# A change to a kernel

A Trainium2 kernel in raw Bass. Each change is traced through the code before it is run; then its result is given, and at the end why.

## The inputs

From the reference program:

~~~python
kernel_name = 'mk_flamingo_gated_d1_seqx_r8_1472a2'
~~~

The reference program's inputs, by name, type and shape:

~~~text
x: float32 [4, 256, 256]
ctx_2048: float32 [4, 1601, 256]
g_xattn: float32 [1]
g_ffn: float32 [1]
L0_xattn_Wq: float32 [256, 256]
L0_xattn_bq: float32 [256]
L0_xattn_Wkv: float32 [256, 512]
L0_xattn_bkv: float32 [512]
L0_xattn_Wp: float32 [256, 256]
L0_xattn_bp: float32 [256]
L0_ffn_router_w: float32 [64, 256]
L0_ffn_gate_up_proj: float32 [64, 128, 256]
L0_ffn_down_proj: float32 [64, 256, 64]
L0_ffn_shared_gate_w: float32 [64, 256]
L0_ffn_shared_up_w: float32 [64, 256]
L0_ffn_shared_down_w: float32 [256, 64]
L0_ffn_shared_expert_gate_w: float32 [1, 256]
~~~

## The kernel

This version passes the check below. Parts that the changes do not touch are left out, as marked.

~~~python
from contextlib import ExitStack
import concourse.bass as bass
from concourse import mybir
F32 = mybir.dt.float32
F32R = mybir.dt.float32r
BF16 = mybir.dt.bfloat16
U8 = mybir.dt.uint8
U32 = mybir.dt.uint32
ALU = mybir.AluOpType
ACT = mybir.ActivationFunctionType
AX = mybir.AxisListType
P = 128
D = 256
KD = D // P
H = 16
HD = D // H
NQ = 1024
QT = NQ // P
NK = 6404
KC = 512
NKC = NK // KC
TAIL = NK - NKC * KC
TAILW = TAIL // 4
VT = 4 * (NKC + 1)
PARTS = 3
QR = PARTS * HD
HP = 64
SC = 1024
SCS = [(a, min(SC, NK - a)) for a in range(0, NK, SC)]
NSC = len(SCS)
UNITS = H * QT
STEPS = UNITS // 2
WG = 4
E = 64
I = 64
EG = 4
NEG = E // EG
TOPK = 8
RW = E + 2
ROUND = 1.5 * 2.0 ** 23
LN255 = 5.541263545158426
LN_EPS = 1e-5
QMIN = 1e-8
def last_axis(ap, n):
    return ap.unsqueeze(len(ap.shape)).broadcast_to(list(ap.shape) + [n])
def middle_axis(ap, n):
    return ap.unsqueeze(1).broadcast_to([ap.shape[0], n, ap.shape[1]])
def product(nc, out, stationary, moving, start, stop, **kw):
    (a_hi, a_lo), (b_hi, b_lo) = stationary, moving
    nc.tensor.matmul(out, a_hi, b_hi, start=start, stop=False, **kw)
    nc.tensor.matmul(out, a_hi, b_lo, start=False, stop=False, **kw)
    return nc.tensor.matmul(out, a_lo, b_hi, start=False, stop=stop, **kw)
class Steps:
    def __init__(self, engine, sem, base=0):
        self.engine, self.sem, self.n, self.base = engine, sem, 0, base
    def then(self, instruction):
        instruction.then_inc(self.sem, 1)
        self.n += 1
        self.engine.wait_ge(self.sem, self.base + self.n)
LN_STEPS = 8
BEFORE_LN = 4
VAR_STEP = 3
def layernorm(nc, dve, steps, x, stats, mv, ln, out, root, ready):
    for t in range(QT):
        done = nc.vector.bn_stats(stats[:, t, :], x[:, t, :])
# ... lines 66 to 83 left out
def projections(nc, io, keep, scratch):
# ... lines 85 to 87 left out
    with ExitStack() as ctx:
        def sb(name, shape, dt=F32):
            return ctx.enter_context(nc.sbuf_tensor(name, shape, dt))
        def psum(name, shape, dt=F32):
            return ctx.enter_context(nc.psum_tensor(name, shape, dt))
        def sem(name):
            return ctx.enter_context(nc.semaphore(name))
# ... lines 95 to 114 left out
        turned = sb("turned", [P, 2, H // 2, KC], BF16)
# ... lines 116 to 157 left out
        LK = 5
        ctx_view = io["ctxT"].rearrange("(k p) n -> p k n", p=P)
        @block.sync
        def _(sp):
            for dst, src in ((x[:, :, :], io["x"].rearrange("(t p) d -> p t d", p=P)),
                             (ident[:, :], io["eye"]),
                             (bq[:, :], io["bq"].broadcast_to([P, D])),
                             (bkv[:, :], io["bkv"].broadcast_to([P, 2 * D])),
                             (wq[:, :, :], io["Wq"].rearrange("(k p) n -> p k n", p=P)),
                             (wkv[:, :, :], io["Wkv"].rearrange("(k p) n -> p k n", p=P))):
                sp.dma_start(dst, src).then_inc(loaded, 16)
            def load(c, par, width):
                sp.dma_start(ctxc[:, par, :, 0:width],
                             ctx_view[:, :, bass.ds(c * KC, width)]).then_inc(ctx_in[par], 16)
            def store(n, par, dram, at, width):
                sp.wait_ge(turned_taken, n + 1)
                for half in range(2):
                    dst = dram.rearrange("(g two) r n -> two r g n", two=2)[half]
                    sp.dma_start(dst[:, :, bass.ds(at, width)],
                                 turned[HP * half:HP * half + QR, par, :, 0:width]).then_inc(stored[par], 16)
            load(0, 0, KC)
            load(1, 1, KC)
            for r in range(2):
                store(r, r, qT_d, r * KC, KC)
            with sp.Fori(0, NKC // 2 - 1) as i:
                for par in range(2):
                    c = 2 * i + par
                    sp.wait_ge(v_ready, c + 1)
                    load(c + 2, par, KC)
                    store(c + 2, par, kT_d, c * KC, KC)
            sp.wait_ge(v_ready, NKC - 1)
            load(NKC, 0, TAIL)
            store(NKC, 0, kT_d, (NKC - 2) * KC, KC)
            store(NKC + 1, 1, kT_d, (NKC - 1) * KC, KC)
            store(NKC + 2, 0, kT_d, NKC * KC, TAIL)
            for n in range(4):
                sp.wait_ge(vint_ready, n + 1)
                sp.dma_start(v_d.rearrange("h p n -> p h n")[:, 4 * n:4 * n + 4, :],
                             vint[:, n % 2].rearrange("p h t d -> p h (t d)")).then_inc(v_stored[n % 2], 16)
            sp.wait_ge(stored[0], 32 * (NKC // 2 + 2))
            sp.wait_ge(stored[1], 32 * (NKC // 2 + 1))
            for b in range(2):
                sp.wait_ge(v_stored[b], 32)
        @block.gpsimd
        def _(pool):
            pool.memset(ones[:, :], 1.0).then_inc(consts, 1)
            pool.memset(parts[:, :, :, :, :].rearrange("p a b h n -> p (a b h n)").bitcast(U32), 0).then_inc(consts, 1)
            pool.memset(vf[:, VT - 4:VT, :], 0.0).then_inc(consts, 1)
            def residuals(c, par):
                pool.wait_ge(hi_done, c + 1)
                if not (isinstance(c, int) and c == 0):
                    pool.wait_ge(kparts, c)
                pool.tensor_tensor(kres[:, :, :].rearrange("p i (h e) -> p i h e", h=H),
                                   kq[:, par].rearrange("p i (h e) -> p i h e", h=H),
                                   parts[:, par, :, :, 0:HD], ALU.subtract).then_inc(res_done, 1)
                pool.wait_ge(mid_done, c + 1)
                pool.tensor_tensor(parts[:, par, :, :, 2 * HD:3 * HD],
                                   kres[:, :, :].rearrange("p i (h e) -> p i h e", h=H),
                                   parts[:, par, :, :, HD:2 * HD], ALU.subtract).then_inc(kparts, 1)
            residuals(0, 0)
            residuals(1, 1)
            with pool.Fori(1, NKC // 2) as i:
                for par in range(2):
                    residuals(2 * i + par, par)
            residuals(NKC, 0)
        @block.scalar
        def _(act):
            act.wait_ge(qsteps, VAR_STEP)
            nc.scalar.activation(ln[:, 1, :], ln[:, 0, :], ACT.Sqrt).then_inc(root, 1)
            for k in range(KD):
                act.wait_ge(hT_turned, k + 1)
                nc.scalar.copy(hT[:, k, :], ptf[:, k * NQ:(k + 1) * NQ]).then_inc(hT_ready, 1)
            def first_parts(c, par):
                act.wait_ge(kq_ready, c + 1)
                act.wait_ge(turned_ready, c + 1)
                nc.scalar.copy(parts[:, par, :, :, 0:HD],
                               kq[:, par].rearrange("p i (h e) -> p i h e", h=H)).then_inc(hi_done, 1)
            def second_parts(c, par):
                act.wait_ge(res_done, c + 1)
                nc.scalar.copy(parts[:, par, :, :, HD:2 * HD],
                               kres[:, :, :].rearrange("p i (h e) -> p i h e", h=H)).then_inc(mid_done, 1)
            def evacuate_item(n, par, uses):
                act.wait_ge(turned_ready, n + 1)
                if not (isinstance(uses, int) and uses == 0):
                    act.wait_ge(stored[par], 32 * uses)
                nc.scalar.copy(turned[:, par, :, :], pt[:, :, :]).then_inc(turned_taken, 1)
            evacuate_item(0, 0, 0)
            first_parts(0, 0)
            evacuate_item(1, 1, 0)
            second_parts(0, 0)
            first_parts(1, 1)
            evacuate_item(2, 0, 1)
            second_parts(1, 1)
            with act.Fori(1, NKC // 2) as i:
                first_parts(2 * i, 0)
                evacuate_item(2 * i + 1, 1, i)
                second_parts(2 * i, 0)
                first_parts(2 * i + 1, 1)
                evacuate_item(2 * i + 2, 0, i + 1)
                second_parts(2 * i + 1, 1)
            first_parts(NKC, 0)
            evacuate_item(NKC + 1, 1, NKC // 2)
            second_parts(NKC, 0)
            evacuate_item(NKC + 2, 0, NKC // 2 + 1)
        @block.tensor
        def _(pe):
            pe.wait_ge(h_ready, 1)
            for k in range(KD):
                for t in range(QT):
                    mm = nc.tensor.transpose(ptf[:, k * NQ + t * P:k * NQ + (t + 1) * P],
                                             h[:, t, k * P:(k + 1) * P], ident[:, :])
                mm.then_inc(hT_turned, 1)
            pe.wait_ge(hT_ready, KD)
            for t in range(QT):
                out = (pk if t < 4 else pv)[:, t % 4, :]
                for k in range(KD):
                    mm = nc.tensor.matmul(out, hT[:, k, t * P:(t + 1) * P], wq[:, k, :],
                                          start=(k == 0), stop=(k == KD - 1))
            mm.then_inc(q_ready, 1)
            def turn(n, par):
                if not (isinstance(n, int) and n == 0):
                    pe.wait_ge(turned_taken, n)
                for i in range(4):
                    for g in range(H // 2):
                        mm = nc.tensor.transpose(
                            pt[:, g, i * P:(i + 1) * P],
                            parts[:, par, i, 2 * g:2 * g + 2, :].rearrange("p a b -> p (a b)"), identb[:, :])
                mm.then_inc(turned_ready, 1)
            def project(c, par, width, loads):
                pe.wait_ge(ctx_in[par], 16 * loads)
                if isinstance(c, int) and c == 0:
                    pe.wait_ge(q_taken, 2)
                else:
                    pe.wait_ge(k_taken, c)
                for i in range(-(-width // P)):
                    m = min(P, width - i * P)
                    for k in range(KD):
                        mm = nc.tensor.matmul(pk[0:m, i, :], ctxc[:, par, k, i * P:i * P + m], wkv[:, k, 0:D],
                                              start=(k == 0), stop=(k == KD - 1))
                mm.then_inc(k_ready, 1)
                if not (isinstance(c, int) and c == 0):
                    pe.wait_ge(v_taken, c)
                for b in range(4):
                    for k in range(KD):
                        mm = nc.tensor.matmul(pv[0:width // 4, b, :], ctxc[:, par, k, b:width:4], wkv[:, k, D:2 * D],
                                              start=(k == 0), stop=(k == KD - 1))
                mm.then_inc(v_ready, 1)
            project(0, 0, KC, 1)
            for r in range(2):
                pe.wait_ge(qparts, r + 1)
                turn(r, r)
            project(1, 1, KC, 1)
            pe.wait_ge(kparts, 1)
            turn(2, 0)
            with pe.Fori(1, NKC // 2) as i:
                for par in range(2):
                    project(2 * i + par, par, KC, i + 1)
                    pe.wait_ge(kparts, 2 * i + par)
                    turn(2 * i + par + 1, 1 - par)
            project(NKC, 0, TAIL, NKC // 2 + 1)
            for c in (NKC - 1, NKC):
                pe.wait_ge(kparts, c + 1)
                turn(c + 2, c % 2)
            pe.wait_ge(vsteps, 1)
            for k in range(KD):
                mm = nc.tensor.transpose(pk[:, 0, k * P:(k + 1) * P], vmax[:, k * P:(k + 1) * P], ident[:, :])
            mm.then_inc(v_turned, 1)
            pe.wait_ge(v_diag, 1)
            mm = nc.tensor.matmul(pk[:, 2, :], ones[:, :], vdiag[:, :, :].rearrange("p k n -> p (k n)"),
                                  start=True, stop=True)
            mm.then_inc(v_bcast, 1)
        @block.vector
        def _(dve):
# ... lines 331 to 336 left out
            for r, bank in enumerate((pk, pv)):
# ... lines 338 to 340 left out
                q.then(nc.vector.tensor_reduce(amax[:, :], kf[:, :, :].rearrange("p i (h e) -> p (i h) e", e=HD),
                                               AX.X, ALU.max, apply_absolute_value=True))
                q.then(nc.vector.tensor_scalar(kscale[:, :], amax[:, :], 1.0 / 127.0, 4 * QMIN, ALU.mult, ALU.max))
                q.then(nc.vector.reciprocal(kinv[:, :], kscale[:, :]))
# ... lines 345 to 356 left out
            def quantise(c, par, rows):
# ... lines 358 to 363 left out
                k.then(nc.vector.tensor_reduce(amax[:, :], heads(kf[:, :, :]), AX.X, ALU.max,
                                               apply_absolute_value=True))
                k.then(nc.vector.tensor_scalar(kscale[:, :], amax[:, :], 1.0 / 127.0, QMIN, ALU.mult, ALU.max))
                k.then(nc.vector.reciprocal(kinv[:, :], kscale[:, :]))
                k.then(nc.vector.tensor_tensor(heads(kr[:, :, :]), heads(kf[:, :, :]), last_axis(kinv[:, :], HD),
                                               ALU.mult))
                k.then(nc.vector.tensor_scalar(kr[:, :, :], kr[:, :, :], ROUND, ROUND, ALU.add, ALU.subtract))
                if not (isinstance(c, int) and c < 2):
                    dve.wait_ge(res_done, c - 1)
                nc.vector.tensor_tensor(heads(kq[:, par]), heads(kr[:, :, :]), last_axis(kscale[:, :], HD),
                                        ALU.mult).then_inc(kq_ready, 1)
                dve.wait_ge(v_ready, c + 1)
                nc.vector.tensor_tensor(vf[0:rows, bass.ds(4 * c, 4), :], pv[0:rows, :, :],
                                        middle_axis(bkv[0:rows, D:2 * D], 4), ALU.add).then_inc(v_taken, 1)
            quantise(0, 0, P)
            quantise(1, 1, P)
            with dve.Fori(1, NKC // 2) as i:
                for par in range(2):
                    quantise(2 * i + par, par, P)
            quantise(NKC, 0, TAILW)
            v = Steps(dve, vsteps)
            dve.wait_ge(v_taken, NKC + 1)
            v.then(nc.vector.tensor_reduce(vmax[:, :], vf[:, :, :].rearrange("p t d -> p d t"), AX.X, ALU.max,
                                           apply_absolute_value=True))
            dve.wait_ge(v_turned, 1)
            v.then(nc.vector.tensor_reduce(vcol[:, :], pk[:, 0, :].rearrange("p (k n) -> p k n", k=KD), AX.X, ALU.max))
            for k in range(KD):
                done = nc.vector.tensor_scalar(vdiag[:, k, :], ident[:, :], vcol[:, k:k + 1], None, ALU.mult)
            done.then_inc(v_diag, 1)
            dve.wait_ge(v_bcast, 1)
            v.then(nc.vector.tensor_scalar(sv[:, :], pk[:, 2, :], 1.0 / 127.0, QMIN, ALU.mult, ALU.max))
            v.then(nc.vector.reciprocal(vinv[:, :], sv[:, :]))
            for n in range(4):
                cols = slice(4 * n * HD, 4 * (n + 1) * HD)
                v.then(nc.vector.tensor_tensor(vr[:, :, :], vf[:, :, cols], middle_axis(vinv[:, cols], VT), ALU.mult))
                if n >= 2:
                    dve.wait_ge(v_stored[n % 2], 16)
                for hh in range(4):
                    done = nc.vector.tensor_scalar(vint[:, n % 2, hh], vr[:, :, hh * HD:(hh + 1) * HD],
                                                   ROUND, ROUND, ALU.add, ALU.subtract)
                done.then_inc(vint_ready, 1)
                dve.wait_ge(vint_ready, n + 1)
def attention(nc, keep, scratch):
    ident, sq, o, sums = keep["ident"], keep["sq"], keep["o"], keep["sums"]
    kT_d, qT_d, v_d = scratch
    LAG_T, LAG_PV = 2, 4
    with ExitStack() as ctx:
        def sb(name, shape, dt=F32):
            return ctx.enter_context(nc.sbuf_tensor(name, shape, dt))
        def psum(name, shape, dt=F32):
            return ctx.enter_context(nc.psum_tensor(name, shape, dt))
        def sem(name):
            return ctx.enter_context(nc.semaphore(name))
        kT = sb("kT", [P, 2, NK], BF16)
        qT = sb("qT", [P, 2, 2 * P], BF16)
        v = sb("v_head", [P, 2, VT, HD], BF16)
        s = sb("s", [P, 2, NK])
        e8 = sb("e8", [P, 2, NK], U8)
        words = sb("words", [P, 2, NKC + 1, P], U32)
        pT = sb("pT", [P, 2, VT, P], BF16)
        smax = sb("smax", [P, 2, NSC])
        nmax = sb("nmax", [P, 2])
        bias = sb("bias", [P, 2])
        ps = psum("ps", [P, 2, SC])
        pw = psum("pw", [P, 3, KC])
        po = psum("po", [P, KC])
        heads_in = [sem("heads_in0"), sem("heads_in1")]
        v_in = [sem("v_in0"), sem("v_in1")]
        const = sem("const")
        scored = sem("scored")
        copied = sem("copied")
        bias_ready = sem("bias_ready")
        exped = sem("exped")
        turned = sem("turned")
        wordsd = sem("wordsd")
        unpacked = sem("unpacked")
        weighed = sem("weighed")
        o_taken = sem("o_taken")
        pool_passed = sem("pool_passed")
        max_ready = sem("max_ready")
        sqf = sq[:, :, :].rearrange("p s j -> p (s j)")
        block = ctx.enter_context(nc.Block())
        def first(n):
            return isinstance(n, int) and n < 2
        @block.sync
        def _(sp):
            def load_heads(st, par, head, group):
                if not first(st):
                    sp.wait_ge(scored, 2 * NSC * (st - 1))
                sp.dma_start(kT[0:QR, par, :],
                             kT_d[bass.ds(head, 1)].rearrange("o r n -> (o r) n")).then_inc(heads_in[par], 16)
                sp.dma_start(qT[0:QR, par, :],
                             qT_d[bass.ds(head, 1), :, bass.ds(group * 2 * P, 2 * P)]
                             .rearrange("o r n -> (o r) n")).then_inc(heads_in[par], 16)
            def load_v(st, par, head):
                if not first(st):
                    sp.wait_ge(weighed, 2 * (st - 1))
                sp.dma_start(v[:, par].rearrange("p t d -> p (t d)"),
                             v_d[bass.ds(head, 1)].rearrange("o p n -> (o p) n")).then_inc(v_in[par], 16)
            sp.wait_ge(const, 2)
            load_heads(0, 0, 0, 0)
            load_heads(1, 1, 1, 0)
            load_v(0, 0, 0)
            load_heads(2, 0, 2, 0)
            load_v(1, 1, 1)
            load_heads(3, 1, 3, 0)
            load_v(2, 0, 2)
            with sp.Fori(2, STEPS // 2) as i:
                group, hp = i // (H // 2), i % (H // 2)
                load_heads(2 * i, 0, 2 * hp, group)
                load_v(2 * i - 1, 1, (2 * hp + H - 1) % H)
                load_heads(2 * i + 1, 1, 2 * hp + 1, group)
                load_v(2 * i, 0, 2 * hp)
            load_v(STEPS - 1, 1, H - 1)
            for par in range(2):
                sp.wait_ge(heads_in[par], 32 * (STEPS // 2))
                sp.wait_ge(v_in[par], 16 * (STEPS // 2))
        @block.tensor
        def _(pe):
            def scores(u, par, j, early, c):
                a, w = SCS[c]
                n = NSC * u + c
                if not (early and u == 0 and c < 2):
                    pe.wait_ge(copied, n - 1)
                for b in range(a, a + w, KC):
                    m = min(KC, a + w - b)
                    mm = nc.tensor.matmul(ps[:, c_buf(par, j, c), b - a:b - a + m], qT[:, par, j * P:(j + 1) * P],
                                          kT[:, par, b:b + m], start=True, stop=True)
                mm.then_inc(scored, 1)
            def c_buf(par, j, c):
                return (NSC * j + c) % 2
            def turn(w_, j, g, early):
                if g == 0 and not early:
                    pe.wait_ge(wordsd, WG * w_)
                if g == 0:
                    pe.wait_ge(exped, w_ + 1)
                if g == WG - 1:
                    pe.wait_ge(wordsd, WG * w_ + 1)
                ew = e8[:, j, :].bitcast(F32)
                for t in range(4 * g, min(4 * g + 4, NKC + 1)):
                    m = min(P, NK // 4 - t * P)
                    mm = nc.tensor.transpose(pw[0:m, g % 3, (t % 4) * P:(t % 4 + 1) * P], ew[:, t * P:t * P + m],
                                             ident[:, :])
                mm.then_inc(turned, 1)
            def weigh(w_, par, j, g, early):
                if g == 0:
                    pe.wait_ge(v_in[par], vcount(w_))
                    if not (early and w_ == 0):
                        pe.wait_ge(o_taken, w_)
                pe.wait_ge(unpacked, WG * w_ + g + 1)
                last = min(16 * g + 16, VT)
                for t in range(16 * g, last):
                    m = min(P, NK // 4 - (t // 4) * P)
                    mm = nc.tensor.matmul(po[:, 0:HD], pT[0:m, j, t, :], v[0:m, par, t, :],
                                          start=(t == 0), stop=(t == VT - 1))
                if g == WG - 1:
                    mm.then_inc(weighed, 1)
            loads = [0]
            def vcount(w_):
                return loads[0]
            def unit(u, i, par, j, early):
                k = 2 * par + j
                t_on = not early or k >= LAG_T
                if j == 0:
                    pe.wait_ge(heads_in[par], 32 * (i + 1))
                for c in range(NSC):
                    scores(u, par, j, early, c)
                    if t_on and c in (1, 2, 3):
                        turn(u - LAG_T, j, c - 1, early and k == LAG_T)
                    if not early:
                        loads[0] = 16 * i
                        if c in (2, 3, 4, 5):
                            weigh(u - LAG_PV, par, j, c - 2, early_pv[0] and k == 0)
                if t_on:
                    turn(u - LAG_T, j, WG - 1, False)
            early_pv = [False]
            for k in range(4):
                unit(k, 0, k // 2, k % 2, True)
            early_pv[0] = True
            for k in range(4):
                unit(4 + k, 1, k // 2, k % 2, False)
            early_pv[0] = False
            with pe.Fori(2, UNITS // 4) as i:
                for k in range(4):
                    unit(4 * i + k, i, k // 2, k % 2, False)
            for k in range(4):
                u = UNITS + k
                loads[0] = 16 * (STEPS // 2)
                if k < LAG_T:
                    for g in range(3):
                        turn(u - LAG_T, k % 2, g, False)
                for g in range(WG):
                    weigh(u - LAG_PV, k // 2, k % 2, g, False)
                if k < LAG_T:
                    turn(u - LAG_T, k % 2, WG - 1, False)
        @block.scalar
        def _(act):
            def exp(u, j, early):
                act.wait_ge(bias_ready, u + 1)
                if not early:
                    act.wait_ge(turned, WG * (u - 1))
                nc.scalar.activation(e8[:, j, :], s[:, j, :], ACT.Exp, bias=bias[:, j:j + 1],
                                     scale=sqf[:, bass.ds(u, 1)], accum_out=sums[:, bass.ds(u, 1)]).then_inc(exped, 1)
            def take_words(w_, j, early):
                if not early:
                    act.wait_ge(unpacked, WG * (w_ - 1))
                for g in range(WG):
                    act.wait_ge(turned, WG * w_ + g + 1)
                    if g < WG - 1:
                        nc.scalar.copy(words[:, j, 4 * g:4 * g + 4, :].rearrange("p t q -> p (t q)"),
                                       pw[:, g, :].bitcast(U32)).then_inc(wordsd, 1)
                    else:
                        nc.scalar.copy(words[0:TAILW, j, NKC, :], pw[0:TAILW, 0, 0:P].bitcast(U32)).then_inc(wordsd, 1)
            exp(0, 0, True)
            exp(1, 1, True)
            take_words(0, 0, True)
            exp(2, 0, False)
            take_words(1, 1, True)
            exp(3, 1, False)
            with act.Fori(2, UNITS // 2) as i:
                for j in range(2):
                    take_words(2 * i + j - 2, j, False)
                    exp(2 * i + j, j, False)
            for j in range(2):
                take_words(UNITS - 2 + j, j, False)
        @block.gpsimd
        def _(pool):
            def unpack(w_, j, early):
                if not early:
                    pool.wait_ge(weighed, w_ - 1)
                for g in range(WG):
                    pool.wait_ge(wordsd, WG * w_ + g + 1)
                    pool.sem_inc(pool_passed, 1)
                    m, a, b = (P, 4 * g, 4 * g + 4) if g < WG - 1 else (TAILW, NKC, NKC + 1)
                    nc.gpsimd.tensor_scalar(
                        pT[0:m, j, 4 * a:4 * b, :].rearrange("p (t b) q -> p t b q", b=4),
                        words[0:m, j, a:b, :].bitcast(U8).rearrange("p t (q b) -> p t b q", b=4),
                        1.0, 0.0, ALU.mult, ALU.add).then_inc(unpacked, 1)
            unpack(0, 0, True)
            unpack(1, 1, True)
            with pool.Fori(1, UNITS // 2) as i:
                for j in range(2):
                    unpack(2 * i + j, j, False)
        @block.vector
        def _(dve):
            nc.vector.memset(kT[:, :, :].rearrange("p a n -> p (a n)").bitcast(U32), 0).then_inc(const, 1)
            nc.vector.memset(qT[:, :, :].rearrange("p a n -> p (a n)").bitcast(U32), 0).then_inc(const, 1)
            def take_o(w_):
                dve.wait_ge(weighed, w_ + 1)
                nc.vector.tensor_copy(o[:, bass.ds(w_ * HD, HD)], po[:, 0:HD]).then_inc(o_taken, 1)
            def unit(u, j, early):
                if not (early and u < 2):
                    dve.wait_ge(exped, u - 1)
                for c, (a, w) in enumerate(SCS):
                    dve.wait_ge(scored, NSC * u + c + 1)
                    nc.vector.tensor_scalar(s[:, j, a:a + w], ps[:, (NSC * j + c) % 2, 0:w], 1.0, None,
                                            ALU.mult, ALU.max, accum_out=smax[:, j, c:c + 1]).then_inc(copied, 1)
                    if c == 1 and not (early and u <= LAG_PV):
                        take_o(u - LAG_PV - 1)
                dve.wait_ge(copied, NSC * (u + 1))
                nc.vector.tensor_reduce(nmax[:, j:j + 1], smax[:, j, :], AX.X, ALU.max, negate=True).then_inc(max_ready, 1)
                dve.wait_ge(max_ready, u + 1)
                nc.vector.tensor_scalar(bias[:, j:j + 1], nmax[:, j:j + 1], sqf[:, bass.ds(u, 1)], LN255,
                                        ALU.mult, ALU.add).then_inc(bias_ready, 1)
            for u in range(6):
                unit(u, u % 2, True)
            with dve.Fori(3, UNITS // 2) as i:
                for j in range(2):
                    unit(2 * i + j, j, False)
            for w_ in range(UNITS - LAG_PV - 1, UNITS):
                take_o(w_)
def ffn(nc, io, keep):
    x, ident, sv, o, sums = keep["x"], keep["ident"], keep["sv"], keep["o"], keep["sums"]
    with ExitStack() as ctx:
        def sb(name, shape, dt=F32):
            return ctx.enter_context(nc.sbuf_tensor(name, shape, dt))
        def psum(name, shape, dt=F32):
            return ctx.enter_context(nc.psum_tensor(name, shape, dt))
        def sem(name):
            return ctx.enter_context(nc.semaphore(name))
        wp = sb("wp", [P, KD, D])
        bp = sb("bp", [P, D])
        gates = sb("gates", [P, 2])
        tgates = sb("tgates", [P, 2])
        rsum = sb("rsum", [P, UNITS])
        on = sb("on", [P, QT, D])
        xT = sb("xT", [P, KD, NQ])
        hT_hi = sb("hT_hi", [P, KD, NQ], F32R)
        hT_lo = sb("hT_lo", [P, KD, NQ], F32R)
        y = sb("y", [P, QT, D])
        stats = sb("stats2", [P, QT, 6])
        mv = sb("mv2", [P, QT, 2])
        ln = sb("ln2", [P, 4, QT])
        router = sb("router", [P, KD, RW])
        router_hi = sb("router_hi", [P, KD, RW], F32R)
        router_lo = sb("router_lo", [P, KD, RW], F32R)
        lmax = sb("lmax", [P, QT])
        probs = sb("probs", [P, QT, E])
        psums = sb("psums", [P, QT])
        top = sb("top", [P, QT, TOPK])
        rest = sb("rest", [P, QT, E])
        sig = sb("sig", [P, QT])
        share = sb("share", [P, QT, E + 1])
        PIECE, WP = 2 * EG * I, KD + 1
        weights = sb("weights", [P, 2, WP, PIECE])
        weights_hi = sb("weights_hi", [P, 2, WP, PIECE], F32R)
        weights_lo = sb("weights_lo", [P, 2, WP, PIECE], F32R)
        th = sb("th", [P, 2, EG * I])
        gl = sb("gl", [P, 2, EG * I])
        gu = sb("gu", [P, 2, EG * I])
        act_in = sb("act_in", [P, 2, EG * I])
        aT_hi = sb("aT_hi", [P, 2, 2 * P], F32R)
        aT_lo = sb("aT_lo", [P, 2, 2 * P], F32R)
        pacc = psum("pacc", [P, QT, D])
        pgu = psum("pgu", [P, 2, 2 * EG * I])
        pat = psum("pat", [P, 2, KC])
        wide = pacc[:, :, :].rearrange("p t d -> p (t d)")
        loaded = sem("loaded3")
        tanhs = sem("tanhs")
        steps = sem("steps3")
        o_ready = sem("o_ready")
        turned = sem("turned3")
# ... lines 686 to 711 left out
        NU = (NEG + 1) * QT
        LAG_T, LAG_D = 2, 3
        SPLIT_AT = (3, 4, 5)
        @block.sync
        def _(sp):
            for dst, src in ((wp[:, :, :], io["Wp"].rearrange("(k p) n -> p k n", p=P)),
                             (bp[:, :], io["bp"].broadcast_to([P, D])),
                             (gates[:, 0:1], io["g_xattn"].broadcast_to([P, 1])),
                             (gates[:, 1:2], io["g_ffn"].broadcast_to([P, 1])),
                             (router[:, :, :], io["router"].rearrange("(k p) n -> p k n", p=P))):
                sp.dma_start(dst, src).then_inc(loaded, 16)
            def load(g, par):
                sp.dma_start(weights[:, par, 0:KD, :], io["gate_up"][bass.ds(g, 1)].rearrange("o (k p) n -> p (o k) n", p=P))\
                  .then_inc(w_in[par], 16)
                sp.dma_start(weights[:, par, KD, :].rearrange("p (k n) -> p k n", k=2),
                             io["down"][bass.ds(g, 1)].rearrange("o (k p) n -> p (o k) n", p=P)).then_inc(w_in[par], 16)
            load(0, 0)
            load(1, 1)
            with sp.Fori(1, NEG // 2) as i:
                for par in range(2):
                    g = 2 * i + par
                    sp.wait_ge(w_split, WP * (g - 1))
                    load(g, par)
            sp.wait_ge(w_split, WP * (NEG - 1))
            sp.dma_start(weights[:, 0, 0:KD, 0:2 * I],
                         io["shared_gate_up"].rearrange("(k p) n -> p k n", p=P)).then_inc(w_in[0], 16)
            sp.dma_start(weights[0:I, 0, KD, 0:D], io["shared_down"]).then_inc(w_in[0], 16)
            out = io["out"].rearrange("(t p) d -> p t d", p=P)
            for half in range(2):
                sp.wait_ge(y_ready, half + 1)
                sp.dma_start(out[:, 4 * half:4 * half + 4, :], y[:, 4 * half:4 * half + 4, :]).then_inc(out_done, 16)
            sp.wait_ge(out_done, 32)
        @block.tensor
        def _(pe):
            def turn_rows(src):
                for k in range(KD):
                    for t in range(QT):
                        mm = nc.tensor.transpose(wide[:, k * NQ + t * P:k * NQ + (t + 1) * P],
                                                 src[:, t, k * P:(k + 1) * P], ident[:, :])
                    mm.then_inc(turned, 1)
# ... lines 752 to 755 left out
            for t in range(QT):
                for k in range(KD):
                    mm = nc.tensor.matmul(pacc[:, t, :], xT[:, k, t * P:(t + 1) * P], wp[:, k, :],
                                          start=(k == 0), stop=(k == KD - 1))
            mm.then_inc(proj, 1)
# ... lines 761 to 770 left out
            def gate_up(n, g, g_par, t, early, width=2 * EG * I):
                if t == 0:
                    pe.wait_ge(w_split, WP * g + KD)
                if not (early and n < 2):
                    pe.wait_ge(gu_done, n - 1)
                for k in range(KD):
                    mm = product(nc, pgu[:, t % 2, 0:width], [h[:, k, t * P:(t + 1) * P] for h in (hT_hi, hT_lo)],
                                 [w[:, g_par, k, 0:width] for w in (weights_hi, weights_lo)],
                                 start=(k == 0), stop=(k == KD - 1))
                mm.then_inc(gu_ready, 1)
            def turn(n, b, early, width=EG * I):
                pe.wait_ge(a_ready, n + 1)
                if not (early and n < 2):
                    pe.wait_ge(aT_ready, n - 1)
                for k in range(-(-width // P)):
                    m = min(P, width - k * P)
                    mm = nc.tensor.transpose(pat[0:m, b, k * P:(k + 1) * P], act_in[:, b, k * P:k * P + m], ident[:, :])
                mm.then_inc(a_turned, 1)
            def add(n, b, g, t, g_par, width=EG * I):
                if t == 0:
                    pe.wait_ge(w_split, WP * (g + 1))
                pe.wait_ge(aT_ready, n + 1)
                for k in range(-(-width // P)):
                    m = min(P, width - k * P)
                    mm = product(nc, pacc[:, t, :], [a[0:m, b, k * P:(k + 1) * P] for a in (aT_hi, aT_lo)],
                                 [w[0:m, g_par, KD, k * D:(k + 1) * D] for w in (weights_hi, weights_lo)],
                                 start=False, stop=False, skip_group_check=True)
                mm.then_inc(added, 1)
            def group(base, g, g_par, early, last=False):
                for t in range(QT):
                    n = base + t
                    gate_up(n, g, g_par, t, early, 2 * I if last else 2 * EG * I)
                    if not (early and n < LAG_T):
                        turn(n - LAG_T, t % 2, early, I if last and t >= LAG_T else EG * I)
                    if not (early and n < LAG_D):
                        same = t >= LAG_D
                        add(n - LAG_D, (t - LAG_D) % 2, g if same else g - 1, (t - LAG_D) % QT,
                            g_par if same else 1 - g_par, I if last and same else EG * I)
            pe.wait_ge(share_ready, 1)
            group(0, 0, 0, True)
            group(QT, 1, 1, False)
            with pe.Fori(1, NEG // 2) as i:
                for par in range(2):
                    group(2 * QT * i + QT * par, 2 * i + par, par, False)
            group(NEG * QT, NEG, 0, False, last=True)
            for t in range(LAG_D):
                n = NU + t
                if t < LAG_T:
                    turn(n - LAG_T, t % 2, False, I)
                add(n - LAG_D, (n - LAG_D) % 2, NEG, QT - LAG_D + t, 0, I)
        @block.scalar
        def _(act):
            act.wait_ge(loaded, 16 * 5)
            nc.scalar.activation(tgates[:, :], gates[:, :], ACT.Tanh).then_inc(tanhs, 1)
            def split_weights(g, par, piece):
                if piece == 0:
                    act.wait_ge(w_in[par], 32 * (g // 2 + 1))
                    if not (isinstance(g, int) and g < 2):
                        act.wait_ge(gu_ready, QT * (g - 1))
                if piece == KD and not (isinstance(g, int) and g < 2):
                    act.wait_ge(added, QT * (g - 1))
                nc.scalar.copy(weights_hi[:, par, piece, :], weights[:, par, piece, :]).then_inc(w_hi, 1)
            for k in range(KD):
                act.wait_ge(turned, k + 1)
                nc.scalar.copy(xT[:, k, :], wide[:, k * NQ:(k + 1) * NQ]).then_inc(xT_ready, 1)
            nc.scalar.copy(router_hi[:, :, :], router[:, :, :]).then_inc(router_split, 1)
            for g in range(2):
                for piece in range(WP):
                    split_weights(g, g, piece)
            act.wait_ge(steps, BEFORE_LN + VAR_STEP)
            nc.scalar.activation(ln[:, 1, :], ln[:, 0, :], ACT.Sqrt).then_inc(root, 1)
            for k in range(KD):
                act.wait_ge(turned, KD + k + 1)
                nc.scalar.copy(hT_hi[:, k, :], wide[:, k * NQ:(k + 1) * NQ]).then_inc(hT_high, 1)
            act.wait_ge(shifted, 1)
            nc.scalar.activation(probs[:, :, :], probs[:, :, :], ACT.Exp).then_inc(exped, 1)
            nc.scalar.activation(sig[:, :], sig[:, :], ACT.Tanh, scale=0.5).then_inc(exped, 1)
            def tanh(n, b, early, width=EG * I):
                act.wait_ge(gu_ready, n + 1)
                if not (early and n < 2):
                    act.wait_ge(gl_ready, n - 1)
                nc.scalar.activation(th[:, b, 0:width], pgu[:, b, 0:width], ACT.Tanh, scale=0.5).then_inc(th_ready, 1)
            def take(n, b, early, width=EG * I):
                act.wait_ge(a_turned, n + 1)
                if not (early and n < 2):
                    act.wait_ge(added, n - 1)
                m, w = (P, width) if width > P else (width, P)
                nc.scalar.copy(aT_hi[0:m, b, 0:w], pat[0:m, b, 0:w]).then_inc(aT_high, 1)
            def unit(n, g, par, t):
                tanh(n, t % 2, False)
                take(n - 2, t % 2, False)
                if t in SPLIT_AT:
                    split_weights(g + 1, 1 - par, SPLIT_AT.index(t))
            tanh(0, 0, True)
            tanh(1, 1, True)
            for n in range(2, 4):
                tanh(n, n % 2, False)
                take(n - 2, n % 2, True)
            for n in range(4, QT):
                tanh(n, n % 2, False)
                take(n - 2, n % 2, False)
            for t in range(QT):
                unit(QT + t, 1, 1, t)
            with act.Fori(1, NEG // 2) as i:
                for par in range(2):
                    for t in range(QT):
                        unit(2 * QT * i + QT * par + t, 2 * i + par, par, t)
            for n in range(NEG * QT, NU + 2):
                if n < NU:
                    tanh(n, n % 2, False, I)
                take(n - 2, n % 2, False, I if n - 2 >= NEG * QT else EG * I)
        @block.gpsimd
        def _(pool):
            def weigh(n, b, t, col, early, experts=EG):
                pool.wait_ge(gu_done, n + 1)
                if not (early and n < 2):
                    pool.wait_ge(a_turned, n - 1)
                w = experts * I
                nc.gpsimd.tensor_tensor(act_in[:, b, 0:w].rearrange("p (e i) -> p e i", e=experts),
                                        gu[:, b, 0:w].rearrange("p (e i) -> p e i", e=experts),
                                        last_axis(share[:, t, bass.ds(col, experts)], I), ALU.mult).then_inc(a_ready, 1)
            def rest_of(par, piece, g):
                pool.wait_ge(w_hi, WP * g + piece + 1)
                nc.gpsimd.tensor_tensor(weights_lo[:, par, piece, :], weights[:, par, piece, :],
                                        weights_hi[:, par, piece, :].bitcast(F32), ALU.subtract).then_inc(w_split, 1)
            def group(g, par, early=False):
                for t in range(QT):
                    weigh(QT * g + t, t % 2, t, EG * g, early)
                    if t in SPLIT_AT and not early:
                        rest_of(1 - par, SPLIT_AT.index(t), g + 1)
            for g in range(2):
                for piece in range(WP):
                    rest_of(g, piece, g)
            pool.wait_ge(share_ready, 1)
            group(0, 0, True)
            group(1, 1)
            with pool.Fori(1, NEG // 2) as i:
                for par in range(2):
                    group(2 * i + par, par)
            for t in range(QT):
                weigh(NEG * QT + t, t % 2, t, E, False, 1)
# ... lines 912 to 961 left out
            def times(n, b, early, width=EG * I):
                dve.wait_ge(th_ready, n + 1)
                if not (early and n < 1):
                    dve.wait_ge(gu_done, n)
                nc.vector.scalar_tensor_tensor(gl[:, b, 0:width], th[:, b, 0:width], 1.0, pgu[:, b, 0:width],
                                               ALU.add, ALU.mult).then_inc(gl_ready, 1)
                dve.wait_ge(gl_ready, n + 1)
                if not (early and n < 2):
                    dve.wait_ge(a_ready, n - 1)
                nc.vector.tensor_tensor(gu[:, b, 0:width], gl[:, b, 0:width], pgu[:, b, width:2 * width],
                                        ALU.mult).then_inc(gu_done, 1)
            def rest_of(n, b, early, width=EG * I):
                dve.wait_ge(aT_high, n + 1)
                if not (early and n < 2):
                    dve.wait_ge(added, n - 1)
                m, w = (P, width) if width > P else (width, P)
                nc.vector.tensor_tensor(aT_lo[0:m, b, 0:w], pat[0:m, b, 0:w], aT_hi[0:m, b, 0:w].bitcast(F32),
                                        ALU.subtract).then_inc(aT_ready, 1)
# ... lines 980 to 996 left out
def program(nc, io):
    with ExitStack() as ctx:
        def sb(name, shape, dt=F32):
            return ctx.enter_context(nc.sbuf_tensor(name, shape, dt))
# ... lines 1001 to 1008 left out
        scratch = (nc.dram_tensor("kT_parts", (H, QR, NK), BF16, kind="Internal").ap(),
                   nc.dram_tensor("qT_parts", (H, QR, NQ), BF16, kind="Internal").ap(),
                   nc.dram_tensor("v_ints", (H, P, VT * HD), BF16, kind="Internal").ap())
# ... lines 1012 to 1014 left out
def kernel(**inputs):
# ... lines 1016 to 1037 left out
    for name, a in arrays.items():
        feed[f"in_{name}"] = np.ascontiguousarray(a)
        io[name] = nc.dram_tensor(f"in_{name}", a.shape, mybir.dt.from_np(a.dtype), kind="ExternalInput").ap()
    io["out"] = nc.dram_tensor("out_x", (NQ, D), F32, kind="ExternalOutput").ap()
# ... lines 1042 to 1045 left out
~~~

## The check

Each version is built for the chip and then run in the instruction-level simulator with its race detector on. The run must end, and the outputs must be finite and agree with the reference within bounds. A version can fail by a data race, a semaphore race, a deadlock, NaN or inf, wrong values, a read of memory that it has not written, or a refusal by the build. The simulator fills memory that was never written with NaN and refuses most reads of bytes that still belong to an earlier tile.

## Change 1, to the kernel above

~~~diff
--- before.py
+++ after.py
@@ -406,7 +406,7 @@
 def attention(nc, keep, scratch):
     ident, sq, o, sums = keep["ident"], keep["sq"], keep["o"], keep["sums"]
     kT_d, qT_d, v_d = scratch
-    LAG_T, LAG_PV = 2, 4
+    LAG_T, LAG_PV = 2, 3
     with ExitStack() as ctx:
         def sb(name, shape, dt=F32):
             return ctx.enter_context(nc.sbuf_tensor(name, shape, dt))
@@ -432,6 +432,7 @@
         const = sem("const")
         scored = sem("scored")
         copied = sem("copied")
+        max_ready = sem("max_ready")
         bias_ready = sem("bias_ready")
         exped = sem("exped")
         turned = sem("turned")
@@ -440,7 +441,6 @@
         weighed = sem("weighed")
         o_taken = sem("o_taken")
         pool_passed = sem("pool_passed")
-        max_ready = sem("max_ready")
         sqf = sq[:, :, :].rearrange("p s j -> p (s j)")
         block = ctx.enter_context(nc.Block())
         def first(n):
@@ -485,77 +485,75 @@
                 n = NSC * u + c
                 if not (early and u == 0 and c < 2):
                     pe.wait_ge(copied, n - 1)
+                if c == 1 and not (early and u < LAG_T + 1):
+                    pe.wait_ge(wordsd, WG * (u - LAG_T))
                 for b in range(a, a + w, KC):
                     m = min(KC, a + w - b)
-                    mm = nc.tensor.matmul(ps[:, c_buf(par, j, c), b - a:b - a + m], qT[:, par, j * P:(j + 1) * P],
+                    mm = nc.tensor.matmul(ps[:, buffer(j, c), b - a:b - a + m], qT[:, par, j * P:(j + 1) * P],
                                           kT[:, par, b:b + m], start=True, stop=True)
                 mm.then_inc(scored, 1)
-            def c_buf(par, j, c):
+            def buffer(j, c):
                 return (NSC * j + c) % 2
             def turn(w_, j, g, early):
-                if g == 0 and not early:
-                    pe.wait_ge(wordsd, WG * w_)
                 if g == 0:
                     pe.wait_ge(exped, w_ + 1)
-                if g == WG - 1:
-                    pe.wait_ge(wordsd, WG * w_ + 1)
+                if g < WG - 1:
+                    if not early:
+                        pe.wait_ge(wordsd, WG * (w_ - 1) + g + 1)
+                    out = pw[:, g, :]
+                else:
+                    out = ps[:, buffer(j, NSC - 1), KC:2 * KC]
                 ew = e8[:, j, :].bitcast(F32)
                 for t in range(4 * g, min(4 * g + 4, NKC + 1)):
                     m = min(P, NK // 4 - t * P)
-                    mm = nc.tensor.transpose(pw[0:m, g % 3, (t % 4) * P:(t % 4 + 1) * P], ew[:, t * P:t * P + m],
+                    mm = nc.tensor.transpose(out[0:m, (t % 4) * P:(t % 4 + 1) * P], ew[:, t * P:t * P + m],
                                              ident[:, :])
                 mm.then_inc(turned, 1)
-            def weigh(w_, par, j, g, early):
+            def weigh(w_, k, steps, g, early):
+                par, j = k // 2, k % 2
                 if g == 0:
-                    pe.wait_ge(v_in[par], vcount(w_))
+                    pe.wait_ge(v_in[par], 16 * steps)
                     if not (early and w_ == 0):
                         pe.wait_ge(o_taken, w_)
                 pe.wait_ge(unpacked, WG * w_ + g + 1)
-                last = min(16 * g + 16, VT)
-                for t in range(16 * g, last):
+                for t in range(16 * g, min(16 * g + 16, VT)):
                     m = min(P, NK // 4 - (t // 4) * P)
                     mm = nc.tensor.matmul(po[:, 0:HD], pT[0:m, j, t, :], v[0:m, par, t, :],
                                           start=(t == 0), stop=(t == VT - 1))
                 if g == WG - 1:
                     mm.then_inc(weighed, 1)
-            loads = [0]
-            def vcount(w_):
-                return loads[0]
-            def unit(u, i, par, j, early):
-                k = 2 * par + j
-                t_on = not early or k >= LAG_T
+            def unit(i, k, early=False):
+                u, par, j = 4 * i + k, k // 2, k % 2
+                turns = not early or u >= LAG_T
+                weighs = not early or u >= LAG_PV
+                kv = (k - LAG_PV) % 4
+                steps = i + 1 if k >= LAG_PV else i
                 if j == 0:
                     pe.wait_ge(heads_in[par], 32 * (i + 1))
                 for c in range(NSC):
                     scores(u, par, j, early, c)
-                    if t_on and c in (1, 2, 3):
-                        turn(u - LAG_T, j, c - 1, early and k == LAG_T)
-                    if not early:
-                        loads[0] = 16 * i
-                        if c in (2, 3, 4, 5):
-                            weigh(u - LAG_PV, par, j, c - 2, early_pv[0] and k == 0)
-                if t_on:
-                    turn(u - LAG_T, j, WG - 1, False)
-            early_pv = [False]
+                    if turns and c < WG - 1:
+                        turn(u - LAG_T, j, c, early and u == LAG_T)
+                    if turns and c == NSC - 1:
+                        turn(u - LAG_T, j, WG - 1, early)
+                    if weighs and 3 <= c <= 5:
+                        weigh(u - LAG_PV, kv, steps, c - 3, early)
+                    if weighs and c == 5:
+                        weigh(u - LAG_PV, kv, steps, WG - 1, early)
             for k in range(4):
-                unit(k, 0, k // 2, k % 2, True)
-            early_pv[0] = True
-            for k in range(4):
-                unit(4 + k, 1, k // 2, k % 2, False)
-            early_pv[0] = False
-            with pe.Fori(2, UNITS // 4) as i:
+                unit(0, k, True)
+            with pe.Fori(1, UNITS // 4) as i:
                 for k in range(4):
-                    unit(4 * i + k, i, k // 2, k % 2, False)
-            for k in range(4):
-                u = UNITS + k
-                loads[0] = 16 * (STEPS // 2)
-                if k < LAG_T:
-                    for g in range(3):
-                        turn(u - LAG_T, k % 2, g, False)
+                    unit(i, k)
+            for u in range(UNITS, UNITS + LAG_PV):
+                if u < UNITS + LAG_T:
+                    for g in range(WG):
+                        if g == WG - 1 and u > UNITS:
+                            pe.wait_ge(wordsd, WG * (u - LAG_T))
+                        turn(u - LAG_T, u % 2, g, False)
+                w_ = u - LAG_PV
                 for g in range(WG):
-                    weigh(u - LAG_PV, k // 2, k % 2, g, False)
-                if k < LAG_T:
-                    turn(u - LAG_T, k % 2, WG - 1, False)
+                    weigh(w_, w_ % 4, w_ // 4 + 1, g, False)
         @block.scalar
         def _(act):
             def exp(u, j, early):
@@ -573,7 +571,8 @@
                         nc.scalar.copy(words[:, j, 4 * g:4 * g + 4, :].rearrange("p t q -> p (t q)"),
                                        pw[:, g, :].bitcast(U32)).then_inc(wordsd, 1)
                     else:
-                        nc.scalar.copy(words[0:TAILW, j, NKC, :], pw[0:TAILW, 0, 0:P].bitcast(U32)).then_inc(wordsd, 1)
+                        nc.scalar.copy(words[0:TAILW, j, NKC, :],
+                                       ps[0:TAILW, (NSC * j + NSC - 1) % 2, KC:KC + P].bitcast(U32)).then_inc(wordsd, 1)
             exp(0, 0, True)
             exp(1, 1, True)
             take_words(0, 0, True)
@@ -618,10 +617,10 @@
                     dve.wait_ge(scored, NSC * u + c + 1)
                     nc.vector.tensor_scalar(s[:, j, a:a + w], ps[:, (NSC * j + c) % 2, 0:w], 1.0, None,
                                             ALU.mult, ALU.max, accum_out=smax[:, j, c:c + 1]).then_inc(copied, 1)
-                    if c == 1 and not (early and u <= LAG_PV):
-                        take_o(u - LAG_PV - 1)
                 dve.wait_ge(copied, NSC * (u + 1))
                 nc.vector.tensor_reduce(nmax[:, j:j + 1], smax[:, j, :], AX.X, ALU.max, negate=True).then_inc(max_ready, 1)
+                if not (early and u < LAG_PV):
+                    take_o(u - LAG_PV)
                 dve.wait_ge(max_ready, u + 1)
                 nc.vector.tensor_scalar(bias[:, j:j + 1], nmax[:, j:j + 1], sqf[:, bass.ds(u, 1)], LN255,
                                         ALU.mult, ALU.add).then_inc(bias_ready, 1)
@@ -630,7 +629,7 @@
             with dve.Fori(3, UNITS // 2) as i:
                 for j in range(2):
                     unit(2 * i + j, j, False)
-            for w_ in range(UNITS - LAG_PV - 1, UNITS):
+            for w_ in range(UNITS - LAG_PV, UNITS):
                 take_o(w_)
 def ffn(nc, io, keep):
     x, ident, sv, o, sums = keep["x"], keep["ident"], keep["sv"], keep["o"], keep["sums"]
~~~

### Trace

1. The hunks, in order:
- `LAG_PV` goes from 4 to 3; `max_ready` is created earlier under the same name.
- `scores` gains a `wordsd` wait at c == 1; `c_buf` becomes `buffer(j, c)`.
- `turn` waits per group on `pw[:, g]`; group 3 moves from `pw` bank 0 to `ps[:, buffer(j, NSC - 1), KC:2*KC]`.
- `weigh` takes k and steps; `vcount` goes.
- `unit`, the PE loop (from i = 1) and the PE tail are rewritten.
- `take_words` reads group 3 from `ps`.
- DVE `take_o` moves after the `nmax` reduce, with lag 3; its tail covers three units.

2. Constants. NK = 6404, NKC = 12, TAIL = 260, TAILW = 65, VT = 52. `SCS` has six chunks of 1024 and one of 260, so NSC = 7. UNITS = 128, WG = 4. PSUM: `ps` takes 4 banks, `pw` 3, `po` 1, eight in all and unchanged.

3. Do the writer and reader of the moved group 3 agree? t = 12 gives columns 0:128 of `out`, m = 1601 - 1536 = 65. PE writes `ps[0:65, buf, 512:640]` and ACT reads `ps[0:TAILW, (NSC * j + NSC - 1) % 2, KC:KC + P]`, the same bytes. buf is 0 for j = 0 and 13 % 2 = 1 for j = 1. ACT may read PSUM, and a bitcast copy to U32 is what the other groups use. Chunk 6 fills only 0:260, the other bank of that buffer, so DVE's read of chunk 6 does not meet the transpose.

4. Is that bank free inside the loop? Its last user in unit u is chunk 4. `scores` at c = 6 waits copied >= 7u+5, which covers chunks 0 to 4, and the turn follows. The next writer is unit u+1 at c = 1: for j = 0, buf 0, buffer(1,1) = 8 % 2 = 0; for j = 1, buf 1, buffer(0,1) = 1. There `pe.wait_ge(wordsd, WG * (u - LAG_T))` with u+1 means words through u-2, exactly what unit u turned. For early units the first such wait is u = 3 with 4, after unit 2 turned w = 0. In-loop reuse closes.

5. Groups 0 to 2 on `pw`. `pe.wait_ge(wordsd, WG * (w_ - 1) + g + 1)` says that group g of the previous unit was taken. For w = 0 (u = 2) it is skipped and nothing was there; for w = 1 the values are 1, 2, 3. ACT increments in order, so this holds.

6. Indices of `weigh`. w = u-3 and kv = (k-3) % 4: k = 3 gives 0, k = 0 gives 1, k = 2 gives 3, matching w % 4. The V load number needed is w//4+1: i+1 for k = 3, otherwise i, which is `steps`. Unit 3: w = 0, v_in[0] >= 16, no `o_taken` wait. Unit 4: w = 1, v_in[0] >= 16, o_taken >= 1. Unit 127: w = 124, v_in[0] >= 512. Tail u = 128..130 weighs 125, 126, 127 with count 32 each. The next load on one `v_in` waits for weighed >= 2(st-1), after both waits of step st-2, so increments do not mix.

7. Can a cycle form? Unit u at c = 0 waits exp(u-2), which needs bias u-2 and turns of u-3, from units u-2 and u-1. At c = 1 it waits take(u-3); on ACT that follows exp(u-2), already waited for. take(u-3) needs unpack(u-5), which needs weighed >= u-6. At c = 3, weigh(u-3) needs unpack(u-3), whose `weighed` condition is u-4, reached in unit u-2, and `o_taken` >= u-3, from DVE unit u-1. DVE unit u calls `take_o(u-3)` after chunk 6; PE weighs u-3 before chunk 6. exp(u) needs turn(u-2, 3), issued in unit u after chunk 6 with no wait on bias u. SP: load_v(2i-1) needs weighed 4i-4, given in unit 4i-2; load_heads(2i+1) behind it serves unit 4i+2. No cycle appears.

8. DVE counts. `for u in range(6)` takes o for 0, 1, 2; the loop takes 3 to 124; the tail takes 125, 126, 127. Every unit is taken once. `max_ready` is still waited for before `bias`, and PE waits for `o_taken` before overwriting `po`.

9. Now the PE tail, where no `scores` call precedes the turn. For u = 128, w = 126, j = 0, group 3 goes to `ps[:, 0, 512:1024]`. Who used that bank last? Unit 127 has j = 1, so buffer(1,5) = 12 % 2 = 0: chunk 5 was written to `ps[:, 0, 0:1024]` and DVE reads it for `s[:, j, a:a + w]`. That read raises `copied` to 7*127+6 = 895. The last `copied` wait on PE is at c = 6 of unit 127: n - 1 = 889+6-1 = 894. Chunk 5 is not covered.

10. Does another wait imply 895? Before the write PE passes these:
- exped >= 127, exp(126), which needs bias_ready 127, from DVE unit 126.
- wordsd >= 501, 502, 503, groups 0 to 2 of take(125). ACT issues take(124), exp(126), take(125), exp(127), so unit 127's bias is not involved. take(125) needs turns 0 to 2 of unit 127 and unpacked >= 496, which are earlier events.
- `if g == WG - 1 and u > UNITS` is false at u = 128, so no wait is added.
- o_taken >= 125, which follows DVE's chunk 5 read, comes only in weigh(125), after the four turns.
Nothing orders the read with the transpose.

11. Is it merely theoretical? DVE reads 1024 PSUM fp32 columns per chunk, about a microsecond each, so chunk 5 finishes roughly six or seven microseconds into unit 127. exp(126) takes about 5.5 µs and three word copies follow, which lands nearby. Either order is possible in time. The Trainium skill's PSUM page says that TensorE writing a bank and quadrant that VectorE reads raises a collision, and asks for a semaphore guard by bank. The bytes 512:640 also overlap directly.

12. At u = 129, group 3 goes to `ps[:, 1, 512:]`: chunk 4 is covered by 894, turn(125)'s words by wordsd >= 508. That one closes.

13. Weighing: in-loop reuse, indices and progress hold. The one fault is the unordered write of turn(126, 3) against DVE's read of unit 127, chunk 5. A detector that follows semaphore order would be expected to report it whatever the timing; one that sees only overlapping times might miss it. The forecast is a data race on `ps` in the PE tail.

Verdict before the run: it fails with a data race (chance of passing: 15 in 100).

### Result

The version failed with a data race.

~~~text
PsumBankConflict: PSUM bank conflict (core 0): PE WRITE(ps) and the earlier DVE READ(ps) both use PSUM bank 1, partitions 0-31, and nothing orders them: the earlier instruction is DVE instruction #1454 and engine PE is only synchronized with DVE instructions through #1453.
Prior Instruction I-2325 : DVE TensorScalarPtr wait:S[scored]>=R[DVE_tmp_2322] out=[dt.float32@s_set+11524:[[12808, 128], [1, 1024]], dt.float32@smax_set+12:[[14, 128], [1, 1]]] in=[dt.float32@ps_set:[[2048, 128], [1, 1024]], 1] op0=AluOpType.mult reverse0=False op1=AluOpType.max reverse1=False apply_transpose=False is_tensor_scalar_addr=False is_scalar_tensor_tensor=False is_tensor_tensor_scan=False negate_second_output=False  update:S[copied]++1
Current Instruction I-1714 :  PE Matmult out=[dt.float32@ps_set+512:[[2048, 65], [1, 128]]] in=[dt.float32@ident_set:[[128, 128], [1, 128]], dt.float32@e8_set+1536:[[3202, 128], [1, 65]]] start_tensor_calc=True stop_tensor_calc=True is_transpose=True tile_size=(128, 128) tile_position=(0, 0)  update:S[turned]++1
~~~

## Trying a fix

Step 10 found this: `smax_set+12` and `s_set+11524` identify unit 127, chunk 5, and `ps_set+512` with `e8_set+1536` is turn(126, 3) at u = 128. PE needs `copied` >= 7 * 128 - 1 = 895 immediately before that transpose; the other tail transpose into `ps`, at u = 129, is already covered.

~~~diff
--- before.py
+++ after.py
@@ -549,4 +549,6 @@
                 if u < UNITS + LAG_T:
                     for g in range(WG):
+                        if g == WG - 1 and u == UNITS:
+                            pe.wait_ge(copied, NSC * UNITS - 1)
                         if g == WG - 1 and u > UNITS:
                             pe.wait_ge(wordsd, WG * (u - LAG_T))
~~~

The wait for `copied` >= 895 puts the DVE read of chunk 5 before the transpose into the same bank. DVE needs only chunks already scored and exp(125), so the wait closes no cycle. At u = 129 the bank's chunk 4 and words are already covered. No memory is added and no semaphore count moves. The remaining risk is a fault that the early stop hid in the last weighings or in the later phase. Chance of passing: 92 in 100.

The patched version passed the check.

The run confirms that the wait for 895 closes the reported conflict and that nothing later fails; the patched version was not run on a chip. It cures the fault; the only overlap given up is the one that was the fault. The cause says the offsets "identify unit 127, chunk 5", but they give only j = 1 and chunk 5, and on the PE side the offsets give only j = 0 and group 3. The units follow from steps 4 and 9: only at u = 128 does the last `copied` wait, 894, leave the bank's last read uncovered.

## Why change 1 failed

A bank and quadrant may be overwritten only when its last read is ordered before the write, for example by a wait for that read's increment or by a chain of waits that leads back to it. Inside the loop a unit's own c = 6 wait covers chunk 4, the bank's last user there. The tail has no `scores` call to carry such a wait.

The passing kernel put group 3 in `pw` bank 0 behind `wordsd`, so its tail never touched `ps`.

By the Trainium skill's PSUM page, a TensorE write meeting a VectorE read in one bank and quadrant raises `PSUM_COLLISION` and can return wrong data. On a chip the fault can show only when the transpose is not late enough to follow the read; it was not run on one.

The trace in hindsight. The forecast was right. Steps 9 and 10 decided it. One side remark is false. Step 7 says that exp(u-2) "needs bias u-2 and turns of u-3". The code waits `turned` >= `WG * (u - 1)`, which for exp(u-2) is 4(u-3), so turns through u-4, issued in PE unit u-2. The true dependency is looser, so the finding that no cycle appears stands. Step 13's expectation about the detector was a guess; the message, which says that "nothing orders them", bears it out. The patched version adds only the wait and passes, which bears out steps 9, 10 and 12 under the simulator.

To carry over. When a PSUM buffer gains a second use inside a loop, check the drain after the loop separately: a wait carried by the loop's other calls is absent there, and its last count may stop one read short of the bank being overwritten.
